# A change to a kernel

A Trainium2 kernel in raw Bass. Each change is traced through the code before it is run; then its result is given, and at the end why.

## The inputs

From the reference program:

~~~python
kernel_name = 'mk_xattn_ffn_d1_seqx_r8_06e3af'
~~~

The reference program's inputs, by name, type and shape:

~~~text
x: float32 [16, 64, 512]
ctx_4096: float32 [16, 64, 512]
L0_xattn_Wq: float32 [512, 512]
L0_xattn_bq: float32 [512]
L0_xattn_Wk: float32 [512, 512]
L0_xattn_bk: float32 [512]
L0_ffn_gate_w: float32 [16, 512]
L0_ffn_w_gate_up: float32 [16, 256, 512]
L0_ffn_w_down: float32 [16, 512, 128]
L0_ffn_shared_w_gate_up: float32 [1024, 512]
L0_ffn_shared_w_down: float32 [512, 512]
~~~

## The kernel

This version passes the check below. Parts that the changes do not touch are left out, as marked.

~~~python
from contextlib import ExitStack
import concourse.bass as bass
from concourse import mybir
F32 = mybir.dt.float32
F32R = mybir.dt.float32r
BF16 = mybir.dt.bfloat16
I32 = mybir.dt.int32
U32 = mybir.dt.uint32
ALU = mybir.AluOpType
ACT = mybir.ActivationFunctionType
AX = mybir.AxisListType
P = 128
def xattn_moe(nc, x, ctx_t, ctx_n, wq_t, wk_t, bq, bk, gate_t, moe_gu_t, moe_dn_t, sh_gu_t, sh_dn_t, out):
    _, NT, D = x.shape
    T = NT * P
    C = D // P
    SEQ = 64
    NE = gate_t.shape[2]
    TOPK = 2
    FE = moe_dn_t.shape[0]
    SC = sh_dn_t.shape[1]
    HALF = NT // 2
    HW = HALF * P
    NS = T * TOPK // P + NE - 1
    SCALE = float(D) ** -0.5
    EPS = 1e-5
    xn_dram = nc.dram_tensor("xn_dram", (T, D), F32, kind="Internal").ap()
    y_dram = nc.dram_tensor("y_dram", (NS * P, D), F32, kind="Internal").ap()
    with ExitStack() as ctx:
        def sb(name, shape, dt=F32):
            return ctx.enter_context(nc.sbuf_tensor(name, shape, dt))
        def sem(name):
            return ctx.enter_context(nc.semaphore(name))
# ... lines 34 to 40 stand in the diff
        moe_gu = at("moe_gu", 0, [P, NE * GUW])
        moe_dn = at("moe_dn", 64, [P, NE * D])
        ctxN = at("ctxN", 0, [P, NT, D])
        kT = at("kT", 16, [P, C, T])
        ctx1T = at("ctx1T", 32, [P, 2, C, HW], F32R)
        qT = at("qT", 32, [P, C, T])
# ... lines 47 to 62 stand in the diff
        gT = [at(f"gT{i}", 112 + 4 * i, [P, 2, C, P], F32R) for i in range(2)]
        sg = [at(f"sg{i}", 168 + i / 2, [P, FE]) for i in range(2)]
# ... lines 65 to 71 stand in the diff
        bks = sb("bks", [P, C])
        ident = sb("ident", [P, P])
        before = sb("before", [P, P], BF16)
        ones = sb("ones", [P, P], BF16)
        iota_f = sb("iota_f", [P, P])
# ... lines 77 to 85 left out
        E = [hsT[0][:, h, :].rearrange("p (t k) -> p t k", t=HALF) for h in range(2)]
# ... lines 87 to 109 left out
        rows = sb("rows", [P, NT, TOPK])
        rows_i = sb("rows_i", [P, NT, TOPK], I32)
        rows_u = sb("rows_u", [P, NT, TOPK], U32)
        slot_i = sb("slot_i", [P, NT, TOPK], I32)
        slot_f = sb("slot_f", [P, NT, TOPK])
        inrow = sb("inrow", [P, NT, TOPK])
# ... lines 116 to 126 stand in the diff
        const_ready = sem("const_ready")
        dve_step = sem("dve_step")
        zeroed = sem("zeroed")
        var_ready = sem("var_ready")
        rstd_ready = sem("rstd_ready")
        xn_ready = sem("xn_ready")
        xn_stored = sem("xn_stored")
        proj_done = sem("proj_done")
        proj_out = sem("proj_out")
        ring_done = sem("ring_done")
        ring_hi = sem("ring_hi")
        ring_out = sem("ring_out")
        score_done = sem("score_done")
        shifted = sem("shifted")
        exp_done = sem("exp_done")
        exp_half = sem("exp_half")
# ... lines 143 to 148 stand in the diff
        gate_done = sem("gate_done")
        up_done = sem("up_done")
        pair_silu = sem("pair_silu")
        pair_out = sem("pair_out")
        picked_ready = sem("picked_ready")
        count_done = sem("count_done")
# ... lines 155 to 161 stand in the diff
        turned = sem("turned")
        w_hi = sem("w_hi")
# ... lines 164 to 169 left out
        h_turned = sem("h_turned")
        hT_out = sem("hT_out")
# ... lines 172 to 179 stand in the diff
        def slot_steps(eng, step):
            for s in range(LOOP0):
                step(s, s)
            with eng.Fori(0, LOOPN) as i:
                for u in range(NG):
                    step(NG * i + (LOOP0 + u), LOOP0 + u)
            for s in range(LOOP0 + NG * LOOPN, NS):
                step(s, s)
        def ge(eng, s, value):
            if not isinstance(value, int) or value > 0:
                eng.wait_ge(s, value)
        def expert_of(eng, s):
            src = slot_exp[0:1, s:s + 1] if isinstance(s, int) else slot_exp[0:1, bass.ds(s, 1)]
            return eng.value_load(src, min_val=0, max_val=NE - 1)
        def raw_gu(e, a):
            return moe_gu[:, bass.ds(e * GUW + a * 2 * FE, 4 * FE)].rearrange("p (c i) -> p c i", c=2)
        block = ctx.enter_context(nc.Block())
        @block.sync
# ... lines 198 to 206 stand in the diff
            load("small", gate[:], gate_t)
            load("ctx1", ctx_raw[1][:], ctx_t[:, :, HW:T])
            load("wq", wq_raw[:], wq_t)
            load("x1", xs[:, HALF:NT, :], x[:, HALF:NT, :])
            load("ctxN", ctxN[:], ctx_n)
            load("shdn", sh_dn[:], sh_dn_t)
            sp.wait_ge(proj_done, 4)
            sp.wait_ge(split_lo["wk"], 1)
            sp.wait_ge(split_lo["wq"], 1)
            load("shgu", sh_raw[:], sh_gu_t)
            gu_flat = moe_gu_t.rearrange("p e c i -> p (e c i)")
            dn_flat = moe_dn_t.rearrange("p e d -> p (e d)")
            sp.wait_ge(proj_done, 16)
            load("gu3", moe_gu[:, 12288:16384], gu_flat[:, 12288:16384])
            sp.wait_ge(split_lo["shgu"], 2)
            load("dn0", moe_dn[:, 0:4096], dn_flat[:, 0:4096])
# ... lines 223 to 230 stand in the diff
                             xn[:, h * HALF:(h + 1) * HALF, :]).then_inc(xn_stored, 16)
            def store(s, m):
# ... lines 233 to 245 stand in the diff
        def _(pool):
            steps = [0]
# ... lines 248 to 252 left out
            then(nc.gpsimd.memset(ident[:], 0.0))
            nc.gpsimd.affine_select(out=ident[:], in_=ident[:], compare_op=ALU.not_equal, fill=1.0, base=0,
                                    pattern=[[-1, P]], channel_multiplier=1).then_inc(const_ready, 1)
# ... lines 256 to 273 stand in the diff
            nc.gpsimd.iota(iota_f[:], pattern=[[1, P]], base=0, channel_multiplier=0,
                           allow_small_or_imprecise_dtypes=True).then_inc(const_ready, 1)
            nc.gpsimd.iota(tile_no[:], pattern=[[1, NT]], base=0, channel_multiplier=0,
                           allow_small_or_imprecise_dtypes=True).then_inc(const_ready, 1)
            nc.gpsimd.iota(tile_row[:], pattern=[[0, 1]], base=0, channel_multiplier=1,
                           allow_small_or_imprecise_dtypes=True).then_inc(const_ready, 1)
            nc.gpsimd.iota(steps128[:], pattern=[[P, 8]], base=0, channel_multiplier=0,
                           allow_small_or_imprecise_dtypes=True).then_inc(const_ready, 1)
            then(nc.gpsimd.memset(lower_e[:], 1.0))
            nc.gpsimd.affine_select(out=lower_e[:], in_=lower_e[:], compare_op=ALU.is_gt, fill=0.0, base=0,
# ... lines 284 to 291 stand in the diff
                ge(pool, turned, s - NG + 1)
                nc.gpsimd.indirect_dma_start(
# ... lines 294 to 310 stand in the diff
                return nc.tensor.matmul(o, w, m, start=start, stop=stop)
            def mm3(o, w, m, start, stop):
# ... lines 313 to 324 stand in the diff
                    last = mm3(bank[n % 4][:], lambda i: w[:, i, c, o * P:(o + 1) * P], lambda i: mov[:, i, c, :],
                               c == 0, c == C - 1)
                last.then_inc(proj_done, 1)
            def ring(m):
                if m >= 2:
                    pe.wait_ge(ring_out, m - 1)
                return bank[4 + m % 2]
            def turn_xn(m, h, xn_before, js):
                for j in js:
                    t = h * HALF + j
                    pe.wait_ge(xn_ready, xn_before + t + 1)
                    b = ring(m + j)
                    for c in range(C):
                        last = nc.tensor.transpose(b[:, c * P:(c + 1) * P], xn[:, t, c * P:(c + 1) * P], ident[:])
                    last.then_inc(ring_done, 1)
            def scores(h):
                pe.wait_ge(proj_out, 12 + 4 * h)
                if h:
                    pe.wait_ge(shifted, 1)
                for j in range(HALF):
                    a = (h * HALF + j) * P
                    for c in range(C):
                        last = mm(bank[6][:, j * P:(j + 1) * P], qT[:, c, a:a + P], kT[:, c, a:a + P],
                                  c == 0, c == C - 1)
                last.then_inc(score_done, 1)
            def turn_exp(h):
                pe.wait_ge(exp_done, h + 1)
                if h:
                    pe.wait_ge(et_out, 1)
                for j in range(HALF):
                    last = nc.tensor.transpose(bank[7][:, j * P:(j + 1) * P], E[h][:, j, :], ident[:])
                last.then_inc(et_done, 1)
            def attend(m, h, js):
                pe.wait_ge(et_out, h + 1)
                pe.wait_ge(ld["ctxN"], 16)
                for j in js:
                    b = ring(m + j)
                    mm(b[:], ET[:, j, :], ctxN[:, h * HALF + j, :], True, True).then_inc(ring_done, 1)
            def shared(h, j, g):
# ... lines 364 to 388 stand in the diff
            pe.wait_ge(split_lo["ctx1"], 1)
            project(4, wkT, ctx1T, 0)
            turn_xn(0, 0, 0, (2, 3))
            for o in range(1, C):
                project(4 + o, wkT, ctx1T, o)
            pe.wait_ge(split_lo["wq"], 1)
            pe.wait_ge(ring_out, 4)
# ... lines 396 to 398 left out
            turn_xn(4, 1, 0, (2, 3))
            project(10, wqT, xT[0], 2)
            project(11, wqT, xT[0], 3)
            pe.wait_ge(ring_out, 8)
            project(12, wqT, xT[1], 0)
            scores(0)
# ... lines 405 to 413 stand in the diff
            pe.wait_ge(proj_out, 16)
            pe.wait_ge(split_lo["shgu"], 2)
            shared(0, 0, 0)
# ... lines 417 to 437 stand in the diff
            pe.wait_ge(const_ready, 9)
            W = NT * NE
            pk = picked[:].rearrange("p t e -> p (t e)")
            mm(bank[7][:, 0:W], before[:], pk, True, False)
            for d in range(1, NT):
                mm(bank[7][:, d * NE:W], ones[:], pk[:, 0:W - d * NE], False, d == NT - 1)
# ... lines 444 to 461 stand in the diff
            def turn(s, m):
                g = m % NG
                pe.wait_ge(gathered[g], 16 * ((s - g) // NG + 1) if isinstance(s, int) else loop_turn(s, m))
                ge(pe, gT_out, s - 1)
                b = bank[4 + m % 2]
                for c in range(C):
                    last = nc.tensor.transpose(b[:, c * P:(c + 1) * P], grow[g][:, c * P:(c + 1) * P], ident[:])
                last.then_inc(turned, 1)
            def gate_up(s, m, chunks):
# ... lines 471 to 474 left out
                for c in chunks:
                    last = mm3(bank[m % 2][:, 0:2 * FE], lambda i: gT[m % 2][:, i, c, :],
                               lambda i: wsp[m % 2][:, i, c, :], c == 0, c == C - 1)
                if C - 1 in chunks:
                    last.then_inc(gu_done, 1)
            def turn_h(s, m):
                pe.wait_ge(h_ready, s + 1)
                ge(pe, hT_out, s - 1)
                nc.tensor.transpose(bank[2 + m % 2][:, 0:P], hh[m % 2][:], ident[:]).then_inc(h_turned, 1)
            def down(s, m, e):
                pe.wait_ge(hT_out, s + 1)
                ge(pe, y_out, s - 1)
                mm(bank[6 + m % 2][:], hT[m % 2][:], moe_dn[:, bass.ds(e * D, D)], True, True).then_inc(y_done, 1)
# ... lines 488 to 490 left out
            def step(s, m):
# ... lines 492 to 494 left out
                if more:
                    turn(s + 1, m + 1)
                gate_up(s, m, (0, 1))
                if m:
                    turn_h(s - 1, m - 1)
# ... lines 500 to 509 stand in the diff
                counter[0] = i
                for u in range(NG):
                    step(NG * i + (LOOP0 + u), LOOP0 + u)
            for s in range(LOOP0 + NG * LOOPN, NS):
# ... lines 514 to 524 stand in the diff
                act.wait_ge(proj_done, n + 1)
# ... lines 526 to 532 stand in the diff
                    act.wait_ge(ring_done, m + j + 1)
                    nc.scalar.copy(xT[h][:, 0, :, j * P:(j + 1) * P],
                                   bank[4 + (m + j) % 2][:].rearrange("p (c t) -> p c t", c=C)).then_inc(ring_hi, 1)
            def softmax_exp(h):
                act.wait_ge(shifted, h + 1)
                for b in range(2):
                    r = slice(b * SEQ, (b + 1) * SEQ)
                    last = nc.scalar.activation(E[h][r, :, r], E[h][r, :, r], ACT.Exp, scale=SCALE)
                    if b == 0:
                        last.then_inc(exp_half, 1)
                last.then_inc(exp_done, 1)
            def et_evac(h):
                act.wait_ge(et_done, h + 1)
                if h:
                    act.wait_ge(ring_done, 12)
                nc.scalar.copy(ET, bank[7][:].rearrange("p (t k) -> p t k", t=HALF)).then_inc(et_out, 1)
            def pair_silu_step(n):
                act.wait_ge(gate_done, n + 1)
# ... lines 551 to 557 stand in the diff
            proj_evac(1, kT, bks, 0, 1)
            hi_of("ctx1", ctx1T[:, 0], ctx_raw[1][:])
            proj_evac(2, kT, bks, 0, 2)
            hi_of("wq", wqT[:, 0], wq_raw[:])
# ... lines 562 to 572 left out
            act.wait_ge(proj_done, 8)
            hi_of("shgu", sh_gu[0][:, 0:2], sh_raw[:, 0:2])
            proj_evac(11, qT, bqs, 0, 3)
            hi_of("shgu", sh_gu[0][:, 2:4], sh_raw[:, 2:4])
            proj_evac(12, qT, bqs, 1, 0)
            softmax_exp(0)
            proj_evac(13, qT, bqs, 1, 1)
            et_evac(0)
            proj_evac(14, qT, bqs, 1, 2)
            proj_evac(15, qT, bqs, 1, 3)
            softmax_exp(1)
# ... lines 584 to 601 stand in the diff
                    .then_inc(w_hi, 1)
            def tokens_hi(s, m):
                act.wait_ge(turned, s + 1)
                ge(act, gu_done, s - 1)
                nc.scalar.copy(gT[m % 2][:, 0], bank[4 + m % 2][:].rearrange("p (c t) -> p c t", c=C))\
                    .then_inc(gT_hi, 1)
            counter = [None]
            def out_y(s, m):
                act.wait_ge(y_done, s + 1)
                if isinstance(s, int):
                    ge(act, y_stored[m % 2], 16 * (s // 2))
# ... lines 613 to 621 stand in the diff
                    e = expert_of(act, s + 2)
                act.wait_ge(gu_done, s + 1)
                ge(act, h_ready, s - 1)
                nc.scalar.activation(sg[m % 2][:], bank[m % 2][:, 0:FE], ACT.Silu).then_inc(silu_done, 1)
                if not (isinstance(s, int) and s + 2 >= NS):
# ... lines 627 to 632 stand in the diff
            with act.Fori(0, LOOPN) as i:
                counter[0] = i
                for u in range(NG):
                    step(NG * i + (LOOP0 + u), LOOP0 + u)
            for s in range(LOOP0 + NG * LOOPN, NS):
# ... lines 638 to 643 stand in the diff
            def then(ins):
                steps[0] += 1
                ins.then_inc(dve_step, 1)
                dve.wait_ge(dve_step, steps[0])
# ... lines 648 to 662 stand in the diff
                for j in js:
                    dve.wait_ge(ring_hi, hi_count(m, j))
                    nc.vector.tensor_tensor(xT[h][:, 1, :, j * P:(j + 1) * P],
                                            bank[4 + (m + j) % 2][:].rearrange("p (c t) -> p c t", c=C),
                                            xT[h][:, 0, :, j * P:(j + 1) * P].bitcast(F32), ALU.subtract)\
                        .then_inc(ring_out, 1)
            def hi_count(m, j):
                return {0: 0, 4: 4, 12: 8, 20: 12}[m] + j + 1
            def softmax_shift(h):
# ... lines 672 to 677 left out
                for b in range(2):
                    r = slice(b * SEQ, (b + 1) * SEQ)
                    last = nc.vector.tensor_tensor(E[h][r, :, r], s[r, :, r],
                                                   mx[r, :].unsqueeze(2).to_broadcast([SEQ, HALF, SEQ]), ALU.subtract)
                    if b == 0:
                        last.then_inc(shift_half, 1)
                last.then_inc(shifted, 1)
# ... lines 685 to 690 left out
            def residual(m, h, js):
                for j in js:
                    t = h * HALF + j
                    dve.wait_ge(ring_done, m + j + 1)
                    nc.vector.scalar_tensor_tensor(out=xs[:, t, :], in0=bank[4 + (m + j) % 2][:],
                                                   scalar=rsum[:, t:t + 1], in1=xs[:, t, :],
                                                   op0=ALU.mult, op1=ALU.add).then_inc(ring_out, 1)
# ... lines 698 to 743 stand in the diff
            nc.vector.tensor_tensor(prob[:], lg, over_e(rmax[:]), ALU.subtract).then_inc(rshift, 1)
            dve.wait_ge(rexp, 1)
            then(nc.vector.tensor_reduce(psm[:], prob[:], AX.X, ALU.add))
# ... lines 747 to 756 left out
            nc.vector.tensor_tensor(picked[:], pick[0][:], pick[1][:], ALU.add).then_inc(picked_ready, 1)
# ... lines 758 to 783 left out
            R = NT * TOPK
            sf = slot_f[:].rearrange("p t k -> p (t k)")
            ir = inrow[:].rearrange("p t k -> p (t k)")
# ... lines 787 to 791 left out
            nc.vector.tensor_tensor(slothot[:, :, 1, :].rearrange("p (t k) s -> p t k s", k=TOPK),
                                    slothot[:, :, 0, :].rearrange("p (t k) s -> p t k s", k=TOPK),
                                    tile_no[:].unsqueeze(2).unsqueeze(3).to_broadcast([P, NT, TOPK, 32]), ALU.mult)\
                .then_inc(slothot_ready, 1)
            dve.wait_ge(slothot_ready, 1)
# ... lines 797 to 805 stand in the diff
            then(nc.vector.tensor_tensor(past[:], last_e[:].unsqueeze(1).to_broadcast([1, 32, NE]),
# ... lines 807 to 818 stand in the diff
                nc.vector.tensor_copy(hT[m % 2][:], bank[2 + m % 2][:, 0:P]).then_inc(hT_out, 1)
            def mul_h(s, m):
                dve.wait_ge(silu_done, s + 1)
                ge(dve, h_turned, s - 1)
                nc.vector.tensor_tensor(hh[m % 2][:], bank[m % 2][:, FE:2 * FE], sg[m % 2][:], ALU.mult)\
                    .then_inc(h_ready, 1)
            def weights_lo(s, m, e, a):
                dve.wait_ge(w_hi, s + 1)
                nc.vector.tensor_tensor(wsp[m % 2][:, 1, a:a + 2, :], raw_gu(e, a),
                                        wsp[m % 2][:, 0, a:a + 2, :].bitcast(F32), ALU.subtract).then_inc(w_lo, 1)
            def tokens_lo(s, m):
                dve.wait_ge(gT_hi, s + 1)
                nc.vector.tensor_tensor(gT[m % 2][:, 1], bank[4 + m % 2][:].rearrange("p (c t) -> p c t", c=C),
                                        gT[m % 2][:, 0].bitcast(F32), ALU.subtract).then_inc(gT_out, 1)
# ... lines 833 to 843 left out
                    weights_lo(s + 1, m + 1, e, 2)
# ... lines 845 to 876 stand in the diff
    import numpy as np
    import concourse.bacc as bacc
    from concourse.bass_utils import run_bass_kernel_spmd
    def feature_chunks(a):
        a = np.asarray(a)
        a = a.reshape(a.shape[:-1] + (a.shape[-1] // 128, 128))
        return np.ascontiguousarray(np.moveaxis(a, (-1, -2), (0, 1)))
# ... lines 884 to 887 left out
    arrays = {
# ... lines 889 to 891 left out
        "wq_t": feature_chunks(L0_xattn_Wq),
        "wk_t": feature_chunks(L0_xattn_Wk),
        "bq": feature_chunks(L0_xattn_bq),
        "bk": feature_chunks(L0_xattn_bk),
# ... lines 896 to 902 stand in the diff
    args = [nc.dram_tensor(n, a.shape, mybir.dt.from_np(a.dtype), kind="ExternalInput").ap()
# ... lines 904 to 909 left out
~~~

## The check

Each version is built for the chip and then run in the instruction-level simulator with its race detector on. The run must end, and the outputs must be finite and agree with the reference within bounds. A version can fail by a data race, a semaphore race, a deadlock, NaN or inf, wrong values, a read of memory that it has not written, or a refusal by the build. The simulator fills memory that was never written with NaN and refuses most reads of bytes that still belong to an earlier tile. The race detector takes semaphore waits and drains, with what follows from them, as order. Queue order serves between TensorE's matmuls and transposes, except in the row-tile case below; on another engine it does not order a compute instruction's write after an earlier compute instruction's read, whatever the distance. It also counts as data races, when nothing orders them, two engines on one PSUM bank and 32-partition quadrant, reads included; two matmuls from different row tiles of one tiling mode into one bank and quadrant; and two Pool instructions in which different Q7 cores both read or both write the same 16 partitions, the cores being counted from each operand's start partition. A wait on an engine's compute instruction covers its earlier compute instructions. Most reads of SBUF or PSUM bytes last written under another tensor's name are refused, padding included.

## Change 1, to the kernel above

~~~diff
--- before.py
+++ after.py
@@ -34,7 +34,7 @@
         bank = [ctx.enter_context(nc.psum_tensor(f"bank{i}", [P, 512], F32)) for i in range(8)]
         KB = 1024
         base = (nc.sbuf_base + 63) // 64 * 64
-        ctx.enter_context(nc.sbuf_tensor("fence", [P, (base - nc.sbuf_base + 184 * KB) // 4 + 8], F32))
+        ctx.enter_context(nc.sbuf_tensor("fence", [P, (base - nc.sbuf_base + 192 * KB) // 4 + 8], F32))
         def at(name, kb, shape, dt=F32):
             return nc.alloc_sbuf_tensor_at(name, shape, dt, offset=base + int(kb * KB))
         GUW = C * 2 * FE
@@ -47,16 +47,19 @@
         wqT = at("wqT", 48, [P, 2, C, D], F32R)
         wk_raw = at("wk_raw", 64, [P, C, D])
         wq_raw = at("wq_raw", 72, [P, C, D])
-        sh_raw = at("sh_raw", 64, [P, C, 2 * SC * P])
+        sh_raw = at("sh_raw", 64, [P, SC, 2, C, P])
         wkT = at("wkT", 96, [P, 2, C, D], F32R)
         ctx_raw = [at(f"ctx_raw{h}", 112 + 8 * h, [P, C, HW]) for h in range(2)]
-        sh_gu = [at(f"sh_gu{i}", 96 + 16 * i, [P, C, 2 * SC * P], F32R) for i in range(2)]
+        sh_gu = [at(f"sh_gu{i}", 96 + 16 * i, [P, SC, 2, C, P], F32R) for i in range(2)]
+        lgT = at("lgT", 0, [NE, 2, HW])
         sh_dn = at("sh_dn", 128, [P, SC, D])
+        sh_dn2 = [at("sh_dn_hi", 120, [P, SC, D], F32R), at("sh_dn_lo", 128, [P, SC, D], F32R)]
         xs = at("xs", 136, [P, NT, D])
         xn = at("xn", 152, [P, NT, D])
         xT = [at("xT0", 80, [P, 2, C, HW], F32R), at("xT1", 168, [P, 2, C, HW], F32R)]
         NG = 4
         grow = [at(f"grow{i}", 152 + 2 * i, [P, D]) for i in range(NG)]
+        rowhot = [at(f"rowhot{n}", 152 + n / 4, [P, P], BF16) for n in range(NT * TOPK)]
         slothot = at("slothot", 156, [P, NT * TOPK, 2, 32], BF16)
         past = at("past", 158, [1, 32, NE])
         wsp = [at(f"wsp{i}", 96 + 8 * i, [P, 2, C, 2 * FE], F32R) for i in range(2)]
@@ -65,7 +68,11 @@
         hh = [at(f"hh{i}", 169 + i / 2, [P, FE]) for i in range(2)]
         hT = [at(f"hT{i}", 170 + i / 2, [P, P]) for i in range(2)]
         ys = [at(f"ys{i}", 172 + 2 * i, [P, D]) for i in range(2)]
-        hsT = [sb("hsT0", [P, SC, HW]), at("hsT1", 160, [P, SC, HW])]
+        hsT = [at("hsT0", 184, [P, SC, HW]), at("hsT1", 160, [P, SC, HW])]
+        hsT_lo = [at("hsT_lo0", 184, [P, SC, HW], F32R), at("hsT_lo1", 160, [P, SC, HW], F32R)]
+        hsT_hi = [at(f"hsT_hi{t}", (176, 96)[t // HALF] + 2 * (t % HALF), [P, SC, P], F32R) for t in range(NT)]
+        NB = 8
+        gback = [at(f"gback{i}", (152, 104)[i // NG] + 2 * (i % NG), [P, D]) for i in range(NB)]
         gate = sb("gate", [P, C, NE])
         gate2 = [sb(f"gate2{i}", [P, C, NE], F32R) for i in range(2)]
         bqs = sb("bqs", [P, C])
@@ -116,11 +123,10 @@
         last_e = sb("last_e", [1, NE])
         slot_e = sb("slot_e", [1, 32])
         slot_exp = sb("slot_exp", [1, 32], I32)
-        rowhot = [sb(f"rowhot{i}", [P, P], BF16) for i in range(4)]
         src_tile = sb("src_tile", [P, 32])
         src_rows = sb("src_rows", [P, 32], U32)
         ld = {n: sem(f"ld_{n}") for n in (
-            "small", "wk0", "wk", "ctx00", "ctx01", "ctx1", "x0", "x1", "wq", "ctxN", "shgu", "shdn", "dn0", "dn1", "gu0", "gu1", "gu2", "gu3")}
+            "small", "key0", "key1", "key2", "key3", "ctx1", "x0", "x1", "wq", "ctxN", "shgu", "shdn", "dn0", "dn1", "gu0", "gu1", "gu2", "gu3")}
         split_hi = {n: sem(f"hi_{n}") for n in ("wk", "ctx1", "wq", "shgu", "gate")}
         split_lo = {n: sem(f"lo_{n}") for n in ("wk", "ctx1", "wq", "shgu", "gate")}
         const_step = sem("const_step")
@@ -143,6 +149,8 @@
         shift_half = sem("shift_half")
         et_done = sem("et_done")
         et_out = sem("et_out")
+        logitT_done = sem("logitT_done")
+        logitT_out = sem("logitT_out")
         logit_done = sem("logit_done")
         rshift = sem("rshift")
         rexp = sem("rexp")
@@ -155,7 +163,7 @@
         exp_table = sem("exp_table")
         slothot_ready = sem("slothot_ready")
         rowhot_ready = sem("rowhot_ready")
-        rowhot_used = sem("rowhot_used")
+        map_done = sem("map_done")
         src_ready = sem("src_ready")
         rows_ready = sem("rows_ready")
         gathered = [sem(f"gathered{i}") for i in range(NG)]
@@ -172,8 +180,12 @@
         y_done = sem("y_done")
         y_out = sem("y_out")
         y_stored = [sem(f"y_stored{i}") for i in range(2)]
-        back = [sem(f"back{i}") for i in range(NG)]
+        back = [sem(f"back{i}") for i in range(NB)]
         back_used = sem("back_used")
+        dn_hi = sem("dn_hi")
+        dn_lo = sem("dn_lo")
+        hs_hi = sem("hs_hi")
+        hs_lo = [sem(f"hs_lo{h}") for h in range(2)]
         stored = sem("stored")
         LOOP0 = 4
         LOOPN = (NS - 1 - LOOP0) // NG
@@ -198,9 +210,8 @@
         def _(sp):
             def load(name, dst, src):
                 sp.dma_start(dst, src).then_inc(ld[name], 16)
-            load("wk0", wk_raw[:, :, 0:P], wk_t[:, :, 0:P])
-            load("ctx01", ctx_raw[0][:, 2:4], ctx_t[:, 2:4, 0:HW])
-            load("wk", wk_raw[:, :, P:D], wk_t[:, :, P:D])
+            for c in range(C):
+                load(f"key{c}", wk_raw[:, c], wk_t[:, c])
             load("x0", xs[:, 0:HALF, :], x[:, 0:HALF, :])
             load("small", bqs[:], bq)
             load("small", bks[:], bk)
@@ -223,8 +234,6 @@
             sp.wait_ge(score_done, 2)
             load("gu1", moe_gu[:, 4096:8192], gu_flat[:, 4096:8192])
             load("gu2", moe_gu[:, 8192:12288], gu_flat[:, 8192:12288])
-            sp.wait_ge(ring_done, 20)
-            load("gu0", moe_gu[:, 0:4096], gu_flat[:, 0:4096])
             for h in range(2):
                 sp.wait_ge(xn_ready, NT + HALF * (h + 1))
                 sp.dma_start(xn_dram[h * HW:(h + 1) * HW, :].rearrange("(t p) d -> p t d", p=P),
@@ -233,13 +242,13 @@
                 sp.wait_ge(y_out, s + 1)
                 dst = y_dram[bass.ds(s * P, P), :] if not isinstance(s, int) else y_dram[s * P:(s + 1) * P, :]
                 sp.dma_start(dst, ys[m % 2][:]).then_inc(y_stored[m % 2], 16)
-            sp.wait_ge(logit_done, 1)
+            sp.wait_ge(logit_done, 2)
+            load("gu0", moe_gu[:, 0:4096], gu_flat[:, 0:4096])
             sp.wait_ge(up_done, SC)
             load("dn1", moe_dn[:, 4096:8192], dn_flat[:, 4096:8192])
             slot_steps(sp, store)
             for t in range(NT):
                 sp.wait_ge(back_used, TOPK * (t + 1))
-                sp.wait_ge(ring_out, 24 + t + 1)
                 sp.dma_start(out[:, t, :], xs[:, t, :]).then_inc(stored, 16)
             sp.wait_ge(stored, 16 * NT)
         @block.gpsimd
@@ -256,18 +265,22 @@
             for h in range(2):
                 then(nc.gpsimd.memset(E[h], 0.0))
             nc.gpsimd.memset(ones[:], 1.0).then_inc(const_ready, 1)
-            def rsqrt(n, a, b):
-                pool.wait_ge(var_ready, n)
+            def rsqrt(n):
+                a = 2 * (n % HALF)
+                b = a + 2
+                pool.wait_ge(var_ready, n + 1)
                 nc.gpsimd.tensor_tensor(out=rstd[:, a:b], in0=vareps[:, a:b], in1=neg_half[:, a:b],
                                         op=ALU.pow).then_inc(rstd_ready, 1)
             pool.wait_ge(const_ready, 3)
             def lo_of(name, n, lo, raw, hi):
                 pool.wait_ge(split_hi[name], n)
                 nc.gpsimd.tensor_tensor(out=lo, in0=raw, in1=hi.bitcast(F32), op=ALU.subtract).then_inc(split_lo[name], 1)
-            rsqrt(1, 0, HALF)
+            rsqrt(0)
+            rsqrt(1)
             lo_of("wq", 1, wqT[:, 1], wq_raw[:], wqT[:, 0])
             lo_of("gate", 1, gate2[1][:], gate[:], gate2[0][:])
-            rsqrt(2, HALF, NT)
+            rsqrt(2)
+            rsqrt(3)
             then(nc.gpsimd.memset(before[:], 1.0))
             nc.gpsimd.affine_select(out=before[:], in_=before[:], compare_op=ALU.is_gt, fill=0.0, base=0,
                                     pattern=[[1, P]], channel_multiplier=-1).then_inc(const_ready, 1)
@@ -284,8 +297,8 @@
                                     pattern=[[1, NE], [-1, NE]], channel_multiplier=0).then_inc(const_ready, 1)
             for i in range(2):
                 lo_of("shgu", i + 1, sh_gu[1][:, 2 * i:2 * i + 2], sh_raw[:, 2 * i:2 * i + 2], sh_gu[0][:, 2 * i:2 * i + 2])
-            rsqrt(3, 0, HALF)
-            rsqrt(4, HALF, NT)
+            for n in range(HALF, 2 * HALF):
+                rsqrt(n)
             pool.wait_ge(src_ready, 1)
             pool.wait_ge(xn_stored, 32)
             for s in range(NS):
@@ -294,17 +307,27 @@
                     out=grow[s % NG][:], out_offset=None, in_=xn_dram,
                     in_offset=bass.IndirectOffsetOnAxis(ap=src_rows[:, s:s + 1], axis=0),
                 ).then_inc(gathered[s % NG], 16)
+                if NG <= s < NG + SC:
+                    c = s - NG
+                    pool.wait_ge(dn_hi, c + 1)
+                    nc.gpsimd.tensor_tensor(out=sh_dn2[1][:, c], in0=sh_dn[:, c], in1=sh_dn2[0][:, c].bitcast(F32),
+                                            op=ALU.subtract).then_inc(dn_lo, 1)
+            for t in range(HALF):
+                pool.wait_ge(hs_hi, t + 1)
+                r = slice(t * P, (t + 1) * P)
+                nc.gpsimd.tensor_tensor(out=hsT_lo[0][:, :, r], in0=hsT[0][:, :, r], in1=hsT_hi[t][:].bitcast(F32),
+                                        op=ALU.subtract).then_inc(hs_lo[0], 1)
             pool.wait_ge(turned, NS)
             pool.wait_ge(y_stored[0], 16 * ((NS + 1) // 2))
             pool.wait_ge(y_stored[1], 16 * (NS // 2))
             pool.wait_ge(rows_ready, 1)
             for n in range(NT * TOPK):
                 t, k = n // TOPK, n % TOPK
-                ge(pool, back_used, n - NG + 1)
+                ge(pool, back_used, n - NB + 1)
                 nc.gpsimd.indirect_dma_start(
-                    out=grow[n % NG][:], out_offset=None, in_=y_dram,
+                    out=gback[n % NB][:], out_offset=None, in_=y_dram,
                     in_offset=bass.IndirectOffsetOnAxis(ap=rows_u[:, t, k:k + 1], axis=0),
-                ).then_inc(back[n % NG], 16)
+                ).then_inc(back[n % NB], 16)
         @block.tensor
         def _(pe):
             def mm(o, w, m, start, stop):
@@ -313,12 +336,13 @@
                 mm(o, w(0), m(0), start, False)
                 mm(o, w(0), m(1), False, False)
                 return mm(o, w(1), m(0), False, stop)
-            def project_raw(o):
+            def project_raw():
                 for c in range(C):
-                    if o == 0 and c == 2:
-                        pe.wait_ge(ld["ctx01"], 16)
-                    last = mm(bank[o][:], wk_raw[:, c, o * P:(o + 1) * P], ctx_raw[0][:, c, :], c == 0, c == C - 1)
-                last.then_inc(proj_done, 1)
+                    pe.wait_ge(ld[f"key{c}"], 32)
+                    for o in range(C):
+                        last = mm(bank[o][:], wk_raw[:, c, o * P:(o + 1) * P], ctx_raw[0][:, c, :], c == 0, c == C - 1)
+                        if c == C - 1:
+                            last.then_inc(proj_done, 1)
             def project(n, w, mov, o):
                 pe.wait_ge(proj_out, n - 3)
                 for c in range(C):
@@ -364,25 +388,34 @@
                 n = h * SC + j
                 if n >= 2:
                     pe.wait_ge(pair_out, n - 1)
-                a = g * SC * P + j * P
                 for c in range(C):
-                    last = mm3(bank[2 * (n % 2) + g][:], lambda i: sh_gu[i][:, c, a:a + P],
+                    last = mm3(bank[2 * (n % 2) + g][:], lambda i: sh_gu[i][:, j, g, c, :],
                                lambda i: xT[h][:, i, c, :], c == 0, c == C - 1)
                 last.then_inc((gate_done, up_done)[g], 1)
-            def shared_down(m, h, js):
-                pe.wait_ge(pair_out, (h + 1) * SC)
-                pe.wait_ge(ld["shdn"], 16)
-                for j in js:
-                    b = ring(m + j)
-                    for c in range(SC):
-                        last = mm(b[:], hsT[h][:, c, j * P:(j + 1) * P], sh_dn[:, c, :], c == 0, c == SC - 1)
-                    last.then_inc(ring_done, 1)
-            pe.wait_ge(ld["wk0"], 16)
-            pe.wait_ge(ld["ctx00"], 16)
-            project_raw(0)
-            pe.wait_ge(ld["wk"], 16)
-            for o in range(1, C):
-                project_raw(o)
+            def logits(h):
+                for c in range(C):
+                    last = mm3(bank[7 - h][0:NE, :], lambda i: gate2[i][:, c, :], lambda i: xT[h][:, i, c, :],
+                               c == 0, c == C - 1)
+                last.then_inc(logitT_done, 1)
+            def turn_logits(h):
+                pe.wait_ge(logitT_out, h + 1)
+                for j in range(HALF):
+                    t = h * HALF + j
+                    last = nc.tensor.transpose(bank[7][:, t * NE:(t + 1) * NE], lgT[:, h, j * P:(j + 1) * P],
+                                               ident[0:NE, 0:NE])
+                last.then_inc(logit_done, 1)
+            def shared_down(t):
+                if t < HALF:
+                    pe.wait_ge(hs_lo[0], t + 1)
+                else:
+                    pe.wait_ge(hs_lo[1], t - HALF + 1)
+                b = ring(24 + t)
+                r = slice(t % HALF * P, (t % HALF + 1) * P)
+                hs = (hsT_hi[t], hsT_lo[t // HALF][:, :, r])
+                for c in range(SC):
+                    last = mm3(b[:], lambda i: hs[i][:, c, :], lambda i: sh_dn2[i][:, c, :], c == 0, c == SC - 1)
+                last.then_inc(ring_done, 1)
+            project_raw()
             pe.wait_ge(const_ready, 2)
             turn_xn(0, 0, 0, (0, 1))
             pe.wait_ge(split_lo["wk"], 1)
@@ -405,9 +438,8 @@
             project(13, wqT, xT[1], 1)
             turn_exp(0)
             project(14, wqT, xT[1], 2)
-            attend(8, 0, (0, 1))
+            attend(8, 0, range(HALF))
             project(15, wqT, xT[1], 3)
-            attend(8, 0, (2, 3))
             scores(1)
             turn_xn(12, 0, NT, (0, 1, 2, 3))
             pe.wait_ge(ring_out, 16)
@@ -417,21 +449,19 @@
             turn_exp(1)
             shared(0, 0, 1)
             attend(16, 1, (0, 1, 2, 3))
+            pe.wait_ge(split_lo["gate"], 1)
+            pe.wait_ge(et_out, 2)
+            logits(0)
             shared(0, 1, 0)
             shared(0, 1, 1)
-            turn_xn(20, 1, NT, (0, 1))
+            turn_xn(20, 1, NT, (0, 1, 2, 3))
+            turn_logits(0)
             shared(0, 2, 0)
-            turn_xn(20, 1, NT, (2, 3))
+            pe.wait_ge(ring_out, 24)
+            pe.wait_ge(shifted, 2)
+            logits(1)
             shared(0, 2, 1)
-            pe.wait_ge(ring_out, 24)
-            pe.wait_ge(split_lo["gate"], 1)
-            pe.wait_ge(shifted, 2)
-            for t in range(NT):
-                a = t % HALF * P
-                for c in range(C):
-                    last = mm3(bank[6][:, t * NE:(t + 1) * NE], lambda i: xT[t // HALF][:, i, c, a:a + P],
-                               lambda i: gate2[i][:, c, :], c == 0, c == C - 1)
-            last.then_inc(logit_done, 1)
+            turn_logits(1)
             shared(0, 3, 0)
             shared(0, 3, 1)
             pe.wait_ge(picked_ready, 1)
@@ -444,18 +474,18 @@
             for t in range(NT):
                 last = mm(bank[6][:, 256:256 + NE], ones[:], picked[:, t, :], t == 0, t == NT - 1)
             last.then_inc(count_done, 1)
-            for j in range(2):
-                for g in range(2):
-                    shared(1, j, g)
+            shared(1, 0, 0)
+            shared(1, 0, 1)
+            shared(1, 1, 0)
             pe.wait_ge(slothot_ready, 2)
             for n in range(NT * TOPK):
                 pe.wait_ge(rowhot_ready, n + 1)
-                mm(bank[7][:, 256:320], rowhot[n % 4][:], slothot[:, n].rearrange("p a s -> p (a s)"), n == 0,
-                   n == NT * TOPK - 1).then_inc(rowhot_used, 1)
-            for j in range(2, SC):
-                for g in range(2):
-                    shared(1, j, g)
-            shared_down(24, 0, (0, 1))
+                last = mm(bank[7][:, 256:320], rowhot[n][:], slothot[:, n].rearrange("p a s -> p (a s)"), n == 0,
+                          n == NT * TOPK - 1)
+            last.then_inc(map_done, 1)
+            shared(1, 1, 1)
+            shared(1, 2, 0)
+            shared(1, 2, 1)
             pe.wait_ge(exp_table, 1)
             for n in ("dn0", "dn1", "gu0", "gu1", "gu2", "gu3"):
                 pe.wait_ge(ld[n], 16)
@@ -500,10 +530,10 @@
                 gate_up(s, m, (2, 3))
                 if m:
                     down(s - 1, m - 1, e)
-            pe.wait_ge(ring_out, 26)
+            turn(0, 0)
+            shared(1, 3, 0)
+            shared(1, 3, 1)
             pe.wait_ge(pair_out, 2 * SC)
-            pe.wait_ge(src_ready, 1)
-            turn(0, 0)
             for s in range(LOOP0):
                 step(s, s)
             with pe.Fori(0, LOOPN) as i:
@@ -514,11 +544,13 @@
                 step(s, s)
             turn_h(NS - 1, NS - 1)
             down(NS - 1, NS - 1, expert_of(pe, NS - 1))
-            shared_down(24, 0, (2, 3))
-            shared_down(28, 1, range(HALF))
+            pe.wait_ge(dn_lo, SC)
+            for t in range(NT):
+                shared_down(t)
         @block.scalar
         def _(act):
-            act.dma_start(ctx_raw[0][:, 0:2], ctx_t[:, 0:2, 0:HW]).then_inc(ld["ctx00"], 16)
+            for c in range(C):
+                act.dma_start(ctx_raw[0][:, c], ctx_t[:, c, 0:HW]).then_inc(ld[f"key{c}"], 16)
             def proj_evac(n, dst, bias, h, o):
                 if n == 0:
                     act.wait_ge(ld["small"], 48)
@@ -526,7 +558,8 @@
                 nc.scalar.activation(dst[:, o, h * HW:(h + 1) * HW], bank[n % 4][:], ACT.Identity,
                                      bias=bias[:, o:o + 1]).then_inc(proj_out, 1)
             def hi_of(name, hi, raw):
-                act.wait_ge(ld[name], 16)
+                if name != "wk":
+                    act.wait_ge(ld[name], 16)
                 nc.scalar.copy(hi, raw).then_inc(split_hi[name], 1)
             def xT_hi(m, h, js):
                 for j in js:
@@ -551,7 +584,8 @@
                 if n >= 2:
                     act.wait_ge(pair_out, n - 1)
                 nc.scalar.activation(silu_s[n % 2][:], bank[2 * (n % 2)][:], ACT.Silu).then_inc(pair_silu, 1)
-            act.wait_ge(ld["wk0"], 16)
+            for c in range(C):
+                act.wait_ge(ld[f"key{c}"], 32)
             hi_of("wk", wkT[:, 0], wk_raw[:])
             proj_evac(0, kT, bks, 0, 0)
             nc.scalar.copy(gate2[0][:], gate[:]).then_inc(split_hi["gate"], 1)
@@ -584,18 +618,24 @@
             xT_hi(12, 0, (0, 1, 2, 3))
             et_evac(1)
             pair_silu_step(0)
+            def logitT_evac(h):
+                act.wait_ge(logitT_done, h + 1)
+                if h == 0:
+                    act.wait_ge(ring_done, 20)
+                nc.scalar.copy(lgT[:, h, :], bank[7 - h][0:NE, :]).then_inc(logitT_out, 1)
+            logitT_evac(0)
             pair_silu_step(1)
-            xT_hi(20, 1, (0, 1))
+            xT_hi(20, 1, range(HALF))
             pair_silu_step(2)
-            xT_hi(20, 1, (2, 3))
+            logitT_evac(1)
             act.wait_ge(rshift, 1)
             nc.scalar.activation(prob[:], prob[:], ACT.Exp).then_inc(rexp, 1)
-            for n in range(3, 2 * SC):
+            for n in range(3, 2 * SC - 1):
                 pair_silu_step(n)
             act.wait_ge(exp_table, 1)
             for n in ("gu0", "gu1", "gu2", "gu3"):
                 act.wait_ge(ld[n], 16)
-            act.wait_ge(up_done, 2 * SC)
+            act.wait_ge(up_done, 2 * SC - 2)
             def weights_hi(s, m, e):
                 ge(act, gu_done, s - 1)
                 nc.scalar.copy(wsp[m % 2][:, 0], moe_gu[:, bass.ds(e * GUW, GUW)].rearrange("p (c i) -> p c i", c=C))\
@@ -613,9 +653,20 @@
                 else:
                     act.wait_ge(y_stored[m % 2], 32 * counter[0] + 16 * (m // 2))
                 nc.scalar.copy(ys[m % 2][:], bank[6 + m % 2][:]).then_inc(y_out, 1)
+            def down_hi(c):
+                nc.scalar.copy(sh_dn2[0][:, c], sh_dn[:, c]).then_inc(dn_hi, 1)
+            def inner_hi(t):
+                r = slice(t % HALF * P, (t % HALF + 1) * P)
+                nc.scalar.copy(hsT_hi[t][:], hsT[t // HALF][:, :, r]).then_inc(hs_hi, 1)
             def step(s, m):
                 if m >= 2:
                     out_y(s - 2, m - 2)
+                if isinstance(s, int):
+                    if s < SC:
+                        down_hi(s)
+                    if s >= NS - 2:
+                        for t in range(2):
+                            inner_hi(2 * (s - NS + 2) + t)
                 if not (isinstance(s, int) and s + 1 >= NS):
                     tokens_hi(s + 1, m + 1)
                 if not (isinstance(s, int) and s + 2 >= NS):
@@ -627,6 +678,10 @@
                     weights_hi(s + 2, m + 2, e)
             weights_hi(0, 0, expert_of(act, 0))
             tokens_hi(0, 0)
+            pair_silu_step(2 * SC - 1)
+            act.wait_ge(up_done, 2 * SC)
+            act.wait_ge(pair_out, 2 * SC)
+            act.wait_ge(ld["shdn"], 16)
             weights_hi(1, 1, expert_of(act, 1))
             for s in range(LOOP0):
                 step(s, s)
@@ -638,6 +693,8 @@
                 step(s, s)
             out_y(NS - 2, NS - 2)
             out_y(NS - 1, NS - 1)
+            for t in range(HALF, NT):
+                inner_hi(t)
         @block.vector
         def _(dve):
             steps = [0]
@@ -648,15 +705,15 @@
             def bn(t):
                 then(nc.vector.bn_stats(stats[:, t, :], xs[:, t, :]))
                 then(nc.vector.bn_aggr(meanvar[:, t, :], stats[:, t, :]))
-            def var(h):
-                a, b = h * HALF, (h + 1) * HALF
+            def var(a, b):
                 nc.vector.tensor_scalar(vareps[:, a:b], meanvar[:, a:b, 1], EPS, None, ALU.add).then_inc(var_ready, 1)
             def lo_of(name, lo, raw, hi):
                 dve.wait_ge(split_hi[name], 1)
                 nc.vector.tensor_tensor(lo, raw, hi.bitcast(F32), ALU.subtract).then_inc(split_lo[name], 1)
-            def normalise(n, h):
-                dve.wait_ge(rstd_ready, n)
+            def normalise(layer, h):
                 for t in range(h * HALF, (h + 1) * HALF):
+                    if t % 2 == 0:
+                        dve.wait_ge(rstd_ready, layer * HALF + t // 2 + 1)
                     nc.vector.tensor_scalar(xn[:, t, :], xs[:, t, :], meanvar[:, t, 0:1], rstd[:, t:t + 1],
                                             ALU.subtract, ALU.mult).then_inc(xn_ready, 1)
             def xT_lo(m, h, js):
@@ -698,46 +755,47 @@
                 for j in js:
                     dve.wait_ge(ring_out, m + j + 1)
                     bn(h * HALF + j)
+                var(h * HALF + js[0], h * HALF + js[0] + 2)
             def pair_mul(n):
                 dve.wait_ge(pair_silu, n + 1)
                 dve.wait_ge(up_done, n + 1)
                 nc.vector.tensor_tensor(hsT[n // SC][:, n % SC, :], bank[2 * (n % 2) + 1][:], silu_s[n % 2][:], ALU.mult)\
                     .then_inc(pair_out, 1)
-            def add_shared(m, j, t):
-                dve.wait_ge(ring_done, m + j + 1)
-                return nc.vector.tensor_tensor(xs[:, t, :], bank[4 + (m + j) % 2][:], xs[:, t, :], ALU.add)
+            def add_shared(t):
+                dve.wait_ge(ring_done, 24 + t + 1)
+                nc.vector.tensor_tensor(xs[:, t, :], bank[4 + t % 2][:], xs[:, t, :], ALU.add).then_inc(ring_out, 1)
             for h in range(2):
                 dve.wait_ge(ld[f"x{h}"], 16)
                 for t in range(h * HALF, (h + 1) * HALF):
                     bn(t)
-                var(h)
+                    if t % 2:
+                        var(t - 1, t + 1)
                 if h == 0:
                     lo_of("wk", wkT[:, 1], wk_raw[:], wkT[:, 0])
-                    normalise(1, 0)
+                    normalise(0, 0)
                     lo_of("ctx1", ctx1T[:, 1], ctx_raw[1][:], ctx1T[:, 0])
                     xT_lo(0, 0, range(HALF))
-            normalise(2, 1)
+            normalise(0, 1)
             xT_lo(4, 1, range(HALF))
             dve.wait_ge(const_step, 3)
             softmax_shift(0)
             softmax_sum(0)
             residual(8, 0, (0, 1))
             residual(8, 0, (2, 3))
-            var(0)
+            normalise(1, 0)
+            xT_lo(12, 0, range(HALF))
             softmax_shift(1)
-            normalise(3, 0)
             softmax_sum(1)
-            xT_lo(12, 0, range(HALF))
             pair_mul(0)
-            residual(16, 1, range(HALF))
-            var(1)
+            residual(16, 1, (0, 1))
+            residual(16, 1, (2, 3))
+            normalise(1, 1)
             pair_mul(1)
-            normalise(4, 1)
             xT_lo(20, 1, range(HALF))
             pair_mul(2)
-            dve.wait_ge(logit_done, 1)
+            dve.wait_ge(logit_done, 2)
             dve.wait_ge(const_ready, 9)
-            lg = bank[6][:, 0:NT * NE].rearrange("p (t e) -> p t e", t=NT)
+            lg = bank[7][:, 0:NT * NE].rearrange("p (t e) -> p t e", t=NT)
             def over_e(ap):
                 return ap.unsqueeze(2).to_broadcast([P, NT, NE])
             then(nc.vector.tensor_reduce(rmax[:], lg, AX.X, ALU.max))
@@ -797,9 +855,7 @@
             nc.vector.tensor_scalar(slothot[:, :, 0, :], slothot[:, :, 0, :], tile_row[:, 0:1], None, ALU.mult)\
                 .then_inc(slothot_ready, 1)
             for n in range(R):
-                if n >= 4:
-                    dve.wait_ge(rowhot_used, n - 3)
-                nc.vector.tensor_scalar(rowhot[n % 4][:], iota_f[:], ir[:, n:n + 1], None, ALU.is_equal)\
+                nc.vector.tensor_scalar(rowhot[n][:], iota_f[:], ir[:, n:n + 1], None, ALU.is_equal)\
                     .then_inc(rowhot_ready, 1)
             pair_mul(5)
             then(nc.vector.tensor_tensor(last_e[:], first[0:1, :], ntile[0:1, :], ALU.add))
@@ -807,12 +863,11 @@
                                          iota_f[0:1, 0:32].unsqueeze(2).to_broadcast([1, 32, NE]), ALU.is_le))
             then(nc.vector.tensor_reduce(slot_e[:], past[:], AX.X, ALU.add))
             nc.vector.tensor_scalar(slot_exp[:], slot_e[:], float(NE - 1), None, ALU.min).then_inc(exp_table, 1)
-            dve.wait_ge(rowhot_used, R)
+            dve.wait_ge(map_done, 1)
             then(nc.vector.tensor_copy(src_tile[:], bank[7][:, 288:320]))
             nc.vector.scalar_tensor_tensor(out=src_rows[:], in0=src_tile[:], scalar=float(P), in1=bank[7][:, 256:288],
                                            op0=ALU.mult, op1=ALU.add).then_inc(src_ready, 1)
             pair_mul(6)
-            pair_mul(7)
             def out_h(s, m):
                 dve.wait_ge(h_turned, s + 1)
                 ge(dve, y_done, s - 1)
@@ -845,32 +900,39 @@
             dve.wait_ge(exp_table, 1)
             e = expert_of(dve, 0)
             weights_lo(0, 0, e, 0)
-            for j in range(2):
-                add_shared(24, j, j).then_inc(ring_out, 1)
             tokens_lo(0, 0)
             weights_lo(0, 0, e, 2)
+            pair_mul(7)
             slot_steps(dve, step)
             out_h(NS - 1, NS - 1)
             def combine(t):
                 for k in range(TOPK):
                     n = t * TOPK + k
-                    dve.wait_ge(back[n % NG], 16 * (n // NG + 1))
+                    dve.wait_ge(back[n % NB], 16 * (n // NB + 1))
                     if k:
                         dve.wait_ge(back_used, n)
-                    last = nc.vector.scalar_tensor_tensor(out=xs[:, t, :], in0=grow[n % NG][:],
+                    last = nc.vector.scalar_tensor_tensor(out=xs[:, t, :], in0=gback[n % NB][:],
                                                           scalar=wtop[:, t, k:k + 1], in1=xs[:, t, :],
                                                           op0=ALU.mult, op1=ALU.add)
                     last.then_inc(back_used, 1)
-            shared_before = {0: 2, 1: 3, 3: 4, 4: 5, 6: 6}
+            def inner_lo(t):
+                dve.wait_ge(hs_hi, t + 1)
+                r = slice(t % HALF * P, (t % HALF + 1) * P)
+                nc.vector.tensor_tensor(hsT_lo[1][:, :, r], hsT[1][:, :, r], hsT_hi[t][:].bitcast(F32), ALU.subtract)\
+                    .then_inc(hs_lo[1], 1)
+            inner_lo(4)
+            add_shared(0)
+            inner_lo(5)
+            add_shared(1)
+            inner_lo(6)
+            inner_lo(7)
+            add_shared(2)
+            shared_before = {1: 3, 3: 4, 4: 5, 5: 6, 7: 7}
             for t in range(NT):
                 if t in shared_before:
-                    j = shared_before[t]
-                    add_shared(24, j, j).then_inc(ring_out, 1)
-                if 2 <= t < NT - 1:
-                    dve.wait_ge(ring_out, 24 + t + 1)
+                    add_shared(shared_before[t])
+                dve.wait_ge(ring_out, 24 + t + 1)
                 combine(t)
-            dve.wait_ge(back_used, TOPK * NT)
-            add_shared(24, NT - 1, NT - 1).then_inc(ring_out, 1)
 _OUT = ((16, 64, 512), 'float32')
 def kernel(x, ctx_4096, L0_xattn_Wq, L0_xattn_bq, L0_xattn_Wk, L0_xattn_bk, L0_ffn_gate_w, L0_ffn_w_gate_up,
            L0_ffn_w_down, L0_ffn_shared_w_gate_up, L0_ffn_shared_w_down):
@@ -896,7 +958,8 @@
         "gate_t": feature_chunks(L0_ffn_gate_w),
         "moe_gu_t": np.ascontiguousarray(feature_chunks(gu).transpose(0, 2, 1, 3)),
         "moe_dn_t": np.ascontiguousarray(np.asarray(L0_ffn_w_down).transpose(2, 0, 1)),
-        "sh_gu_t": feature_chunks(L0_ffn_shared_w_gate_up),
+        "sh_gu_t": np.ascontiguousarray(feature_chunks(L0_ffn_shared_w_gate_up).reshape(128, 4, 2, 4, 128)
+                                        .transpose(0, 3, 2, 1, 4)),
         "sh_dn_t": feature_chunks(L0_ffn_shared_w_down),
     }
     nc = bacc.Bacc("TRN2", target_bir_lowering=False, num_devices=1)
~~~

### Trace

1. The diff, hunk by hunk.
   - Fence grows 184 to 192 KiB. sh_raw and sh_gu become [P,SC,2,C,P].
   - New overlays: lgT at 0, sh_dn2 at 120/128, rowhot at 152, hsT0 at 184, hsT_lo at 184/160, hsT_hi at 176../96.., gback at 152../104...
   - Semaphores: key0-3 replace wk0, wk, ctx00 and ctx01. New are logitT_done, logitT_out, map_done, dn_hi, dn_lo, hs_hi, hs_lo and back[8].
   - SP: key loads; gu0 now waits logit_done 2; the ring_out wait before out is dropped.
   - Pool: rsqrt per pair of tiles, dn_lo and hs_lo work, 8 gback buffers.
   - PE: project_raw is c-major; logits are transposed; shared_down becomes three-pass and moves last.
   - ACT and DVE follow.

2. Sizes: D=512 and T=1024, so NT=8, C=4, HALF=4, HW=512. moe_gu spans 0-64 KiB as four 4096-column loads. GUW = 4·2·FE with FE=128 is 1024, and 16384/1024 gives NE=16. sh_dn [P,SC,512] at 128 up to xs at 136 gives SC=4. NS = 16+15 = 31, LOOPN = 26//4 = 6, so the loop covers s=4..27 and the tail is 28..30.

3. Space: hsT0 moves from its own 8 KiB to 184-192 and the fence grows by 8 KiB; rowhot frees 4·256 B. The total falls by about 1 KiB.

4. Opening. key{c} receives 16 from SP and 16 from ACT, and PE waits 32, the full sum, so both have landed. project_raw opens four groups in banks 0..3, one per bank, start at c==0, and increments proj_done 4 times in order o. ACT waits all keys at 32 before hi_of("wk"). DVE lo_of wk waits split_hi, which follows those waits. Pool waits split_hi for wq and gate. ctx_raw[0] is read only by PE. sh_raw over wk_raw/wq_raw still waits proj_done 4, split_lo wk and wq.

5. var_ready order: DVE emits var(0,2), var(2,4), var(4,6), var(6,8), then residual(8) twice and residual(16) twice, which is n=0..7. Pool's rsqrt(n): n=4 gives a=0, n=7 gives a=6. normalise(1,h) waits 4+t//2+1: 5,6 and 7,8. Does Pool reach rsqrt(4) in time? It first does lo_of shgu, which needs ACT's hi_of after proj_done 8, early enough. rstd rewritten at n=4 was read by layer 0 normalise on DVE, which precedes the var increment through later dve_step waits. var's read of meanvar follows bn's `then`.

6. DVE reorder: xT_lo(12) now precedes softmax_shift(1). It needs ring_hi from xT_hi(12), which ACT issues after softmax_exp(1), which waits shifted 2.
   ACT prints `softmax_exp(1)`, then `xT_hi(12, 0, (0, 1, 2, 3))` and et_evac(1). That hunk header begins at 584 old / 618 new, and its context starts with xT_hi(12). The order on ACT is therefore softmax_exp(1), then xT_hi(12).
   softmax_exp(1) does `act.wait_ge(shifted, h + 1)`, that is 2. shifted reaches 2 only in softmax_shift(1). On DVE the new order is `normalise(1, 0)`, `xT_lo(12, 0, range(HALF))`, `softmax_shift(1)`. xT_lo(12) waits `ring_hi` at 8+j+1 = 9, given by xT_hi(12) or by something else. Is this a cycle?

7. The line numbers decide it. The list prints "... lines 584 to 601 stand in the diff" after softmax_exp(1) at line 583. Old line 584 is therefore the hunk's first line, `xT_hi(12, 0, (0, 1, 2, 3))`, and nothing lies between. The last kept lines before it, `proj_evac(14...)`, `proj_evac(15...)`, `softmax_exp(1)`, are untouched context.
   ring_hi increments come only from xT_hi: 4 from m=0, 4 from m=4, then m=12. Lines 562 to 572 are left out; they hold the proj_evac 3..10 and xT_hi(0)/xT_hi(4) calls. hi_count's table `{0: 0, 4: 4, 12: 8, 20: 12}` shows that m=12 begins at 9, and exactly one xT_hi(12) call with all four tiles is printed, after softmax_exp(1).

8. Can softmax_exp(1) pass early? shifted is incremented in softmax_shift once per call: `last.then_inc(shifted, 1)`, while the b==0 increment goes to shift_half. Calls are softmax_shift(0) and softmax_shift(1), so shifted stays at 1 until the second. PE's scores(1) also waits `shifted` 1 only.
   So ACT stops at softmax_exp(1) on shifted≥2, while DVE stops at xT_lo(12, j=0) on ring_hi≥9. Each waits on the other's later instruction.

9. Does the diff show the old DVE order as a check? Before: `softmax_shift(1)`, `normalise(3, 0)`, `softmax_sum(1)`, `xT_lo(12...)`. There shifted reached 2 first, ACT passed softmax_exp(1) and then ran xT_hi(12). In the new order `xT_lo(12, 0, range(HALF))` is an added line above `softmax_shift(1)` and the later one is removed. The added `dve.wait_ge(ring_hi, hi_count(m, j))` is at the head of the j loop, so the first trip blocks.
   Could ACT's queue let xT_hi(12) start before softmax_exp(1)? The wait is issued by the same sequencer, and the Trainium skill says ScalarE is strict FIFO, so it cannot.

10. Other places, briefly.
    - lgT at 0 overlays ctxN's first 4 KiB (lgT is 2·512·4 = 4096 B); logitT_evac(0) waits ring_done 20, after attend(16). gu0 waits logit_done 2 before it overwrites lgT.
    - gback 4..7 at 104-112 overlays wsp1, whose last use is at an odd slot; Pool waits y_stored for all slots first.
    - hsT_hi[4..7] at 96-104 overlay wsp0; out_y(NS-1) on ACT waits y_done, after the last gate_up.
    - rowhot at 152-156 overlays xn tiles 0 and 1, last read by turn_xn and the xn_dram store. Its DVE write lies behind routing, but the wait on xn_stored would be in an unseen part (lines 758 to 791), so this stays open.
    - shared(1,3) after turn(0,0): step waits are unaffected, since pair_silu_step(7) follows tokens_hi(0) on ACT.

11. Ranking: the cycle of steps 6-9 is met on every schedule, since both waits are unconditional, and it stops the kernel before routing begins. The xn/rowhot overlay is later and only open. The forecast is a deadlock: ACT held at shifted≥2, DVE at ring_hi≥9.

Verdict before the run: it deadlocks (chance of passing: 6 in 100).

### Result

The version deadlocked.

~~~text
DeadlockException: Deadlock detected!
simulate(): machine quiescent with 29 timeline(s) still parked — deadlock:
  core 0 I-156: parked on SemWait { wait: SyncWait { sync_type: semaphore, id: 134, ant_name: Some("xn_ready"), wait_mode: sem_ge_imm, wait_value: Some(16), wait_reg: None }, receive_overhead_ns: 0 }
  core 0 I-1860: parked on SemWait { wait: SyncWait { sync_type: semaphore, id: 142, ant_name: Some("shifted"), wait_mode: sem_ge_imm, wait_value: Some(2), wait_reg: None }, receive_overhead_ns: 8 }
  core 0 I-2377: parked on SemWait { wait: SyncWait { sync_type: semaphore, id: 139, ant_name: Some("ring_hi"), wait_mode: sem_ge_imm, wait_value: Some(9), wait_reg: None }, receive_overhead_ns: 7 }
[cut]
~~~

## Trying a fix

Steps 6 to 9 found it: I-1860 is `softmax_exp(1)` at `shifted` 2, I-2377 is `xT_lo(12, ...)` at `ring_hi` 9, and I-156 at `xn_ready` 16 merely follows. The rest is cut. A repair must issue `softmax_shift(1)` before `xT_lo(12, ...)`; `normalise(1, 0)` can stay early.

~~~diff
--- before.py
+++ after.py
@@ -784,6 +784,6 @@
             residual(8, 0, (2, 3))
             normalise(1, 0)
+            softmax_shift(1)
             xT_lo(12, 0, range(HALF))
-            softmax_shift(1)
             softmax_sum(1)
             pair_mul(0)
~~~

`softmax_shift(1)` needs only the scores, which do not depend on `xT_lo(12, ...)`. It raises `shifted` to 2, ScalarE reaches `xT_hi(12, ...)`, and `ring_hi` can pass 9. No space or count changes. The risk is a fault hidden behind the stop, chiefly `rowhot` over `xn`; the older `slothot` overlay likely already has the needed store wait before it. The later handshakes and overlays recount cleanly, so a pass is the likelier end. Chance of passing: 82 in 100.

The patched version passed the check.

The run confirms the cure (simulator only, not on a chip): the two calls now go in an order that ScalarE can follow, with no added wait. It gives up `xT_lo(12, ...)` ahead of `softmax_shift(1)`, but keeps `normalise(1, 0)` early. "A repair must" is too strong: `xT_hi(12, ...)` before `softmax_exp(1)` would also open the cycle. "needs only the scores" and "The later handshakes and overlays recount cleanly" rest partly on left-out lines. No run tested the other hunks alone.

## Why change 1 failed

An engine runs its stream in order, so a wait holds back every later increment of that engine. Two engines stop for good when each waits for an increment that stands behind the other's wait. Before the change, DVE issued the shift of the second half first, so ACT could get past its exponential and feed the transposes' split. The Trainium skill's page on debugging hangs names an unsatisfiable set of waits as a cause of hangs, so a chip would hang too (not run).

The trace in hindsight. Steps 6 to 8 decided it. Step 7's "Old line 584 is therefore the hunk's first line" holds: the header `@@ -584,18 +618,24 @@` is followed at once by `xT_hi(12, 0, (0, 1, 2, 3))`.

Step 9's "The added `dve.wait_ge(ring_hi, hi_count(m, j))`" is not accurate: that wait stands unchanged in the kernel, and the change only moved the call to `xT_lo`; the wait does block the first trip, as the step says. Step 10's "rowhot at 152-156 overlays xn tiles 0 and 1" holds: a tile is 512·4 B = 2 KiB, and 16 rowhot of 256 B, a quarter KiB apart, fill 4 KiB, which is two tiles. Its "stays open" rests on left-out lines; the patched version keeps that layout and passed, so the simulator found no fault there. The chip is not settled by it.

To carry over. When a change moves a call that waits on another engine ahead of the call that feeds that engine, compare the issue orders of the engines involved and look for a cycle of two or more waits, in which the increment that each needs stands behind the next wait.
